# A change to a kernel

A Trainium2 kernel in raw Bass. Each change is traced through the code before it is run; then its result is given, and at the end why.

## The inputs

From the reference program:

~~~python
kernel_name = 'mk_prb_d2_jaxref_r8_d7b606'
~~~

The reference program's inputs, by name, type and shape:

~~~text
L0_attn_x: float32 [16, 512, 128]
L0_attn_wq: float32 [128, 128]
L0_attn_bq: float32 [128]
L0_attn_wk: float32 [32, 128]
L0_attn_bk: float32 [32]
L0_attn_wv: float32 [32, 128]
L0_attn_bv: float32 [32]
L0_attn_wo: float32 [128, 128]
L0_attn_bo: float32 [128]
L0_ffn_norm1_w: float32 [128]
L0_ffn_norm2_w: float32 [128]
L0_ffn_Wq: float32 [128, 128]
L0_ffn_Wdkv: float32 [64, 128]
L0_ffn_Wuk: float32 [128, 64]
L0_ffn_Wuv: float32 [128, 64]
L0_ffn_Wo: float32 [128, 128]
L0_ffn_ln_g: float32 [64]
L0_ffn_ln_b: float32 [64]
L0_ffn_gate_w: float32 [4, 128]
L0_ffn_gate_b: float32 [4]
L0_ffn_W1: float32 [4, 512, 128]
L0_ffn_b1: float32 [4, 512]
L0_ffn_W2: float32 [4, 128, 512]
L0_ffn_b2: float32 [4, 128]
L1_attn_Wq: float32 [128, 128]
L1_attn_bq: float32 [128]
L1_attn_Wk: float32 [128, 8]
L1_attn_bk: float32 [8]
L1_attn_Wv: float32 [128, 8]
L1_attn_bv: float32 [8]
L1_attn_Wo: float32 [128, 128]
L1_attn_bo: float32 [128]
L1_ffn_w_gate: int32 [384, 128]
L1_ffn_w_up: int32 [384, 128]
L1_ffn_w_down: int32 [128, 384]
~~~

## The kernel

This version passes the check below. Parts that the changes do not touch are left out, as marked.

~~~python
from contextlib import ExitStack
import numpy as np
import concourse.bass as bass
# ... lines 4 to 9 stand in the diff
AX = mybir.AxisListType
P = 128
BATCH, SEQ, D = 16, 512, 128
TILES = SEQ // P
HEADS, HD = 16, 8
GROUP = 4
GROUPS = HEADS // GROUP
VW = 32
KV0 = 4
LATENT = 64
EXPERTS, HIDDEN = 4, 512
HCH = HIDDEN // P
FF1 = 384
FCH = FF1 // P
# ... lines 24 to 36 stand in the diff
_at = 0
for _n, _w in (("a_wq", 128), ("a_wk", KCH["A"]), ("a_wv", 32), ("a_wo", 128),
               ("m_wq", 128), ("m_wqs", 128), ("m_wdkv", LATENT), ("m_wo", 128), ("gate", EXPERTS),
               ("b_wq", 128), ("b_wk", KCH["B"]), ("b_wv", HD), ("b_wo", 128)):
# ... lines 41 to 47 left out
for _n, _w in (("a_bv", 32), ("a_bo", 128), ("gate_b", EXPERTS), ("b2", EXPERTS * D), ("b_bv", HD), ("b_bo", 128)):
    RCOLS[_n] = (_at, _at + _w)
    _at += _w
RN = _at
PERIOD = 12
START = {"M": 3.0, "A": 7.0, "B": 23.0}
# ... lines 54 to 62 stand in the diff
    def put(t, name, *args):
        out.append((t + LEAD, len(out), name, args))
    def packs(t, s):
        for r in range(PRODUCTS):
            put(t + 0.35 + 0.09 * r, "pack", s, r)
    put(-0.9, "x_load")
# ... lines 69 to 86 left out
    packs(3.523, "ak")
    put(3.472, "a_v")
    for a in "MAB":
# ... lines 90 to 101 stand in the diff
            e = s + LAG + g + 1.188
            put(e, "out_copy", a, g)
            put(e + 0.183, "out_turn", a, g)
    for a in "MAB":
        e = START[a] + LAG + 3 + 1.188 + 0.183 + 0.149
# ... lines 107 to 143 left out
def ordered(late={}):
    rows = ((t + late.get(name, 0.0), order, name, args) for t, order, name, args in stages())
# ... lines 146 to 164 left out
def kernel_program(nc, x, w_all, w_lat, v_all, r_all, w1, w2, wi_up, wi_down, rope, out):
# ... lines 166 to 170 left out
    with ctx:
        def sb(name, shape, dt=F32):
            return ctx.enter_context(nc.sbuf_tensor(name, shape, dt))
        def pb(name):
            return ctx.enter_context(nc.psum_tensor(name, [P, 512], F32))
        def sem(name):
            return ctx.enter_context(nc.semaphore(name))
# ... lines 178 to 181 left out
        w1s = sb("w1s", [P, EXPERTS * HIDDEN])
        w2s = sb("w2s", [P, EXPERTS, HCH, D])
        wgu = sb("wgu", [P, 2 * FF1])
# ... lines 185 to 190 stand in the diff
        bn = sb("bn", [P, 2, TILES, 6])
        mv = sb("mv", [P, 2, TILES, 2])
        sq = sb("sq", [P, 7, TILES])
# ... lines 194 to 207 left out
        latT = sb("latT", [P, SEQ])
        lbn = sb("lbn", [P, TILES, 6])
        lmv = sb("lmv", [P, TILES, 2])
        lsq = sb("lsq", [P, 2, TILES])
        rope_s = sb("rope_s", [P, SEQ])
# ... lines 213 to 225 stand in the diff
        rc = sb("rc", [P, 2, 16])
        otok = sb("otok", [P, TILES, D])
        oT = sb("oT", [P, SEQ])
# ... lines 229 to 236 left out
        hid = sb("hid", [P, NH, SEQ])
# ... lines 238 to 240 left out
        s1 = s2 = misc = bank
        pv = [pb(f"pv_{i}") for i in range(NPV)]
# ... lines 243 to 250 stand in the diff
                ("xr_T", 1), ("xn_T", 1), ("r2_T", 1), ("x1_T", 1),
                ("mq_ps", 2), ("mk_ps", 2), ("rope_dve", 4), ("mq_full", 1), ("mk_full", 1),
# ... lines 253 to 265 left out
        for s in ("mq", "mk", "aq", "ak", "bq", "bk"):
            declare(f"{s}_split", PARTS)
            declare(f"{s}_packed", 16 * PRODUCTS)
        for a in "MBA":
            declare(f"{a}_s1_ps", 64)
            declare(f"{a}_s1_read", 64)
# ... lines 272 to 278 stand in the diff
            declare(f"{a}_osb", GROUPS)
            declare(f"{a}_ot_ps", GROUPS)
            declare(f"{a}_rc", GROUPS)
            declare(f"{a}_otok", GROUPS)
            declare(f"{a}_oT_ps", 1)
            declare(f"{a}_oT", 1)
            declare(f"{a}_o_ps", 1)
        declare("M_masked", GROUPS * CAUSAL_UNITS)
        class At:
# ... lines 288 to 291 left out
            def prev(self):
                return At(self.i, self.o + 1, self.times)
        def total(b, name, k=None):
            per = PER[name]
            k = per if k is None else k
            return (b.i - b.o) * per + k if isinstance(b.i, int) else b.times[per] + (k - b.o * per)
        names = [0]
        def in_register(eng, b, name, k=None):
            if isinstance(b.i, int):
                return total(b, name, k)
            per = PER[name]
            names[0] += 1
            with eng.register(f"value_{names[0]}") as value:
                eng.reg_add(value, b.times[per], (per if k is None else k) - b.o * per)
            return value
        def last_user(b, turn, key, name, k, eng=None):
            was = turn.get(key)
            turn[key] = (name, k, b.o)
            if was is None:
                return []
            n, kk, o = was
            at = At(b.i, o, b.times)
            return [(sig[n], total(at, n, kk) if eng is None else in_register(eng, at, n, kk))]
        def walk(eng, steps, turns, table=table):
            def iteration(i, times=None):
                for t in turns:
                    for key in t:
                        n, k, o = t[key]
                        t[key] = (n, k, o + 1)
                for _, _, name, args, o in table:
                    if name in steps and not (isinstance(i, int) and not 0 <= i - o < BATCH):
                        steps[name](At(i, o, times), *args)
            for i in range(LAST + 1):
                iteration(i)
            before = [dict(t) for t in turns]
            with eng.Fori(LAST + 1, BATCH) as i:
                times = {}
                with ExitStack() as held:
                    for per in sorted(set(PER.values())):
                        count = held.enter_context(eng.register(f"times_{per}_{eng.engine.name}"))
                        eng.reg_mul(count, i, per)
                        times[per] = eng.snap(count, donate=True, min_val=(LAST + 1) * per, max_val=BATCH * per)
                    iteration(i, times)
            assert before == [dict(t) for t in turns]
            for i in range(BATCH, BATCH + LAST):
                iteration(i)
        SPARE, SLOT, BANK, BANK2 = {}, {}, {}, {}
        for _, _, name, args, _ in table:
# ... lines 340 to 353 left out
        def spread(ap, n):
            return ap.unsqueeze(2).broadcast_to([ap.shape[0], ap.shape[1], n])
        def four(ap):
            return ap.rearrange("p (t d) -> p t d", t=TILES)
        def causal_parts(u):
            kind, h = divmod(u, GROUP)
            if kind == 0:
# ... lines 361 to 390 stand in the diff
                sp.dma_start(wi[:, 2 * FF1:3 * FF1], wi_down).then_inc(ld_int, 16)
            def batch(ap, b):
# ... lines 393 to 396 left out
            def x_load(b):
# ... lines 398 to 407 left out
                    load_rest()
            def shift_turn(b, a, g):
# ... lines 410 to 424 stand in the diff
                    value = in_register(sp, b, f"{s}_split")
                    sp.wait_ge(setup_pool, 1)
                    sp.wait_ge(sig[f"{s}_split"], value)
                    if not b.first:
                        value = in_register(sp, b.prev, f"{a}_s2_ps")
                        sp.wait_ge(setup_pool, 1)
                        sp.wait_ge(sig[f"{a}_s2_ps"], value)
                    if not b.first:
# ... lines 433 to 445 stand in the diff
                    value = in_register(sp, b, "y_ready")
# ... lines 447 to 453 stand in the diff
        def _(pe):
            banks = {}
            pe.wait_ge(ld_w, 16 * 5)
            pe.wait_ge(setup_pool, 1)
            turn_bank, turn_pv = {}, {}
            def misc_bank(b, name, k):
                m = SPARE[name, k]
                for s_last, value in last_user(b, turn_bank, m, name, k):
                    pe.wait_ge(s_last, value)
                return misc[m]
            def turns4(dst, src, name):
                for t in range(TILES):
                    ins = pe.transpose(dst[:, P * t:P * t + P], src[:, t, :], ident[:])
                ins.then_inc(sig[name], 1)
            def turn(b, what):
                src, ready, done = {"xr": (factored, "xr_ready", "xr_T"), "xn": (xn, "xn_ready", "xn_T"),
# ... lines 470 to 479 left out
            def m_lat(b):
                pe.wait_ge(sig["xr_T"], total(b, "xr_T"))
                m = misc_bank(b, "lat_copied", 1)
                for t in range(TILES):
                    ins = pe.matmul(m[:, LATENT * t:LATENT * t + LATENT], xrT[:, P * t:P * t + P], wc("m_wdkv"),
                                    start=True, stop=True)
                ins.then_inc(sig["lat_ps"], 1)
            def m_lat_turn(b):
# ... lines 488 to 491 left out
                for t in range(TILES):
                    ins = pe.transpose(m[0:LATENT, P * t:P * t + P], latn[:, t, :], ident[:])
                ins.then_inc(sig["latT_ps"], 1)
# ... lines 495 to 498 left out
            def values(b, src, weight, width, done, name):
                m = misc_bank(b, done, 1)
                for t in range(TILES):
                    ins = pe.matmul(m[:, width * t:width * t + width], src[:, P * t:P * t + P], weight,
                                    start=True, stop=True)
                ins.then_inc(sig[name], 1)
# ... lines 505 to 520 left out
            def score_max(b, a, g, u):
# ... lines 522 to 524 left out
                    pe.wait_ge(sig[f"{low}q_packed"], total(b, f"{low}q_packed"))
                    pe.wait_ge(sig[f"{low}k_packed"], total(b, f"{low}k_packed"))
                t, h = u // GROUP, GROUP * g + u % GROUP
# ... lines 528 to 553 stand in the diff
                pe.wait_ge(sig[probabilities], total(b, probabilities, UNITS2[a] * g + end))
                if g == 0 and r == 0:
                    values_in = f"{a.lower()}v_ready"
                    pe.wait_ge(sig[values_in], total(b, values_in))
                if r == 0:
                    for s_last, value in last_user(b, turn_pv, g % NPV, f"{a}_osb", g + 1):
                        pe.wait_ge(s_last, value)
                parts = [(u, *part) for u in range(first, end) for part in unit_parts(a, u)]
                for u, hh, c, col, q in sorted(parts, key=lambda part: (part[2], part[1])):
                    ins = pe.matmul(pv[g % NPV][32 * hh:32 * hh + VW, SEQ - q:SEQ],
                                    vv[a][:, c, KHEAD[a](GROUP * g + hh), :], probs[:, SLOT[a, g, u], col:col + q],
                                    start=(c == 0), stop=last_in_head(a, u, c), tile_position=(0, 32 * hh))
                ins.then_inc(sig[f"{a}_pv"], 1)
            def out_turn(b, a, g):
                m = misc_bank(b, f"{a}_otok", g + 1)
                pe.wait_ge(sig[f"{a}_osb"], total(b, f"{a}_osb", g + 1))
                for t in range(TILES):
                    ins = pe.transpose(m[:, P * t:P * t + P], osb[:, g % 2, P * t:P * t + P], ident[:])
                ins.then_inc(sig[f"{a}_ot_ps"], 1)
# ... lines 573 to 576 left out
            def o_proj(b, a):
                m = misc_bank(b, {"M": "x2_ready", "A": "gqa_added", "B": "y_ready"}[a], 1)
                pe.wait_ge(sig[f"{a}_oT"], total(b, f"{a}_oT"))
                for t in range(TILES):
                    ins = pe.matmul(m[:, P * t:P * t + P], oT[:, P * t:P * t + P], wc(f"{a.lower()}_wo"),
                                    start=True, stop=True)
                ins.then_inc(sig[f"{a}_o_ps"], 1)
            def gate(b):
                m = misc_bank(b, "logits", 1)
                pe.wait_ge(sig["r2_T"], total(b, "r2_T"))
                for t in range(TILES):
                    ins = pe.matmul(m[:, EXPERTS * t:EXPERTS * t + EXPERTS], r2T[:, P * t:P * t + P], wc("gate"),
                                    start=True, stop=True)
                ins.then_inc(sig["gate_ps"], 1)
            def up(b, e, c):
                n = HCH * e + c
                if b.first and n == 0:
                    pe.wait_ge(ld_moe, 16 * 2)
                m = misc_bank(b, "hid_act" if n % 2 else "hid_dve", n // 2 + 1)
                pe.matmul(m[:], w1s[:, P * n:P * n + P], r2T[:], start=True, stop=True).then_inc(sig["up_ps"], 1)
            def down(b, e, half):
# ... lines 598 to 600 left out
                for t in range(2 * half, 2 * half + 2):
                    for c in range(HCH):
                        ins = pe.matmul(m[:, P * (t % 2):P * (t % 2) + P],
                                        hid[:, (HCH * e + c) % NH, P * t:P * t + P], w2s[:, e, c, :],
                                        start=(c == 0), stop=(c == HCH - 1))
                ins.then_inc(sig["down_ps"], 1)
            def ff_up(b, c):
                if b.first and c == 0:
                    pe.wait_ge(setup_dve, 3)
# ... lines 610 to 612 left out
            def ff_down(b):
                m = misc_bank(b, "res_b", 1)
                pe.wait_ge(sig["ff_hid"], total(b, "ff_hid"))
                for t in range(TILES):
                    for c in range(FCH):
                        ins = pe.matmul(m[:, P * t:P * t + P], hf[:, c, P * t:P * t + P], wd[:, c, :],
                                        start=(c == 0), stop=(c == FCH - 1))
                ins.then_inc(sig["ffd_ps"], 1)
            steps = dict(turn=turn, m_q=m_q, m_lat=m_lat, m_lat_turn=m_lat_turn, m_k=m_k, m_v=m_v,
                         a_q=a_q, a_k=a_k, a_v=a_v, b_q=b_q, b_k=b_k, b_v=b_v, score_max=score_max,
                         shift_turn=shift_turn, score_exp=score_exp, probs_v=probs_v, out_turn=out_turn,
                         o_turn=o_turn, o_proj=o_proj, gate=gate, up=up, down=down, ff_up=ff_up, ff_down=ff_down)
            walk(pe, steps, [turn_bank, turn_pv])
# ... lines 626 to 633 stand in the diff
            def stats(b, src, bns, mvs, chain, done):
                for t in range(TILES):
                    ins = v.bn_stats(bns[:, t, :], src[:, t, :])
                ins.then_inc(sig[chain], 1)
                value = in_register(v, b, chain)
                v.wait_ge(setup_pool, 1)
                v.wait_ge(sig[chain], value)
                for t in range(TILES):
                    ins = v.bn_aggr(mvs[:, t, :], bns[:, t, :])
                ins.then_inc(sig[done], 1)
            def x_norm(b):
                v.wait_ge(sig["x_loaded"], total(b, "x_loaded"))
                if not b.first:
                    v.wait_ge(sig["x_rstd"], total(b.prev, "x_rstd"))
                stats(b, xs, bn[:, 0], mv[:, 0], "x_bn", "x_stats")
            def normed(dst, src, mvs, rstd, name):
                for t in range(TILES):
                    ins = v.tensor_scalar(dst[:, t, :], src[:, t, :], mvs[:, t, 0:1], rstd[:, t:t + 1],
                                          ALU.subtract, ALU.mult)
                ins.then_inc(sig[name], 1)
            def x_scaled(b):
                v.wait_ge(sig["x_rstd"], total(b, "x_rstd"))
                if not b.first:
                    v.wait_ge(sig["turned_xn"], total(b.prev, "turned_xn"))
                if not b.first:
                    v.wait_ge(sig["xr_ready"], total(b.prev, "xr_ready"))
                if not b.first:
                    v.wait_ge(sig["x2_ready"], total(b.prev, "x2_ready"))
# ... lines 662 to 665 left out
            def x1_scaled(b):
                v.wait_ge(sig["x1_rstd"], total(b, "x1_rstd"))
                for s_last, value in last_user(b, turn_factored, 0, "turned_x1", 1):
                    v.wait_ge(s_last, value)
                normed(factored, acc, l1mv, sq1[:, 1], "x1n_ready")
            def rope_mul(b, s, first, factor):
                for s_last, value in last_user(b, turn_full, s[1], f"{s}_split", PARTS):
                    v.wait_ge(s_last, value)
                for j, dst in enumerate((full[s[1]], rope_s)):
                    v.wait_ge(sig[f"{s}_ps"], total(b, f"{s}_ps", j + 1))
                    if j:
                        for s_last, value in last_user(b, turn_full, "rope_s", f"{s}_full", 1):
                            v.wait_ge(s_last, value)
# ... lines 679 to 685 left out
            def m_lat(b):
                v.wait_ge(sig["lat_ps"], total(b, "lat_ps"))
                if not b.first:
                    v.wait_ge(sig["latn_ready"], total(b.prev, "latn_ready"))
                v.tensor_copy(lat[:].rearrange("p t n -> p (t n)"),
                                     misc[SPARE["lat_copied", 1]][:, 0:TILES * LATENT]).then_inc(sig["lat_copied"], 1)
                v.wait_ge(sig["lat_copied"], total(b, "lat_copied"))
                if not b.first:
                    v.wait_ge(sig["lat_rstd"], total(b.prev, "lat_rstd"))
                stats(b, lat, lbn, lmv, "lat_bn", "lat_stats")
            def m_lat_turn(b):
                v.wait_ge(sig["lat_rstd"], total(b, "lat_rstd"))
                if not b.first:
                    v.wait_ge(sig["latT_ps"], total(b.prev, "latT_ps"))
                normed(latn, lat, lmv, lsq[:, 1], "latn_ready")
                v.wait_ge(sig["latT_ps"], total(b, "latT_ps"))
                if not b.first:
                    v.wait_ge(sig["mv_ps"], total(b.prev, "mv_ps"))
# ... lines 704 to 706 left out
            def query(b, s, ps, bias):
                v.wait_ge(sig[ps], total(b, ps, 1))
                for s_last, value in last_user(b, turn_full, s[1], f"{s}_split", PARTS):
                    v.wait_ge(s_last, value)
                v.tensor_scalar(full[s[1]][:], misc[SPARE[f"{s}_full", 1]][:], vcol(bias), SCALE,
                                       ALU.add, ALU.mult).then_inc(sig[f"{s}_full"], 1)
            def key(b, s, ps, bias, n):
                v.wait_ge(sig[ps], total(b, ps, 2))
                for s_last, value in last_user(b, turn_full, s[1], f"{s}_split", PARTS):
                    v.wait_ge(s_last, value)
                v.tensor_scalar(full[s[1]][0:n, :], misc[SPARE[f"{s}_full", 1]][0:n, :], vcol(bias, n), None,
                                       ALU.add).then_inc(sig[f"{s}_full"], 1)
            def value(b, a, ps, bias, done):
                n = kh[a]
                v.wait_ge(sig[ps], total(b, ps, 3))
                if not b.first:
                    v.wait_ge(sig[f"{a}_pv"], total(b.prev, f"{a}_pv"))
                src = misc[SPARE[done, 1]][:, 0:TILES * n * HD].rearrange("p (t h d) -> p t h d", t=TILES, d=HD)
                bv = rowv(bias).rearrange("p (h d) -> p h d", d=HD).unsqueeze(1).broadcast_to([P, TILES, n, HD])
                v.tensor_tensor(vv[a][:, :, :, 0:HD], src, bv, ALU.add).then_inc(sig[done], 1)
# ... lines 727 to 733 stand in the diff
                if a != "M":
                    v.wait_ge(sig[f"{a}_s1_ps"], total(b, f"{a}_s1_ps", n + 1))
                    v.tensor_reduce(mx[:, g % 2, at:at + 1], s1[BANK[a, g, u]][:], AX.X, ALU.max) \
                        .then_inc(sig[f"{a}_s1_read"], 1)
                else:
                    value = in_register(v, b, "M_s1_ps", n + 1)
                    v.wait_ge(setup_pool, 1)
                    v.wait_ge(sig["M_s1_ps"], value)
                    keys, bank = P * (t + 1), s1[BANK[a, g, u]]
                    v.tensor_tensor_reduce(bank[:, 0:keys], bank[:, 0:keys], mask[:, SEQ - keys:SEQ], 1.0, LOWEST,
                                           ALU.add, ALU.max, mx[:, g % 2, at:at + 1]).then_inc(sig["M_s1_read"], 1)
            def out_turn(b, a, g):
# ... lines 746 to 748 left out
                v.reciprocal(r, m[:, :, :, HD]).then_inc(sig[f"{a}_rc"], 1)
                v.wait_ge(sig[f"{a}_rc"], total(b, f"{a}_rc", g + 1))
                if g == 0:
                    for s_last, value in last_user(b, turn_otok, 0, f"{a}_oT_ps", 1):
                        v.wait_ge(s_last, value)
                dst = otok[:, :, GROUP * HD * g:GROUP * HD * (g + 1)].rearrange("p t (h d) -> p t h d", h=GROUP)
# ... lines 755 to 757 left out
            def o_proj(b, a):
                v.wait_ge(sig[f"{a}_o_ps"], total(b, f"{a}_o_ps"))
                if a == "M":
                    if not b.first:
                        v.wait_ge(sig["r2_ready"], total(b.prev, "r2_ready"))
                    if not b.first:
                        v.wait_ge(sig["acc_base"], total(b.prev, "acc_base", 1))
# ... lines 765 to 792 left out
                v.tensor_reduce(lmax[:], lg[:], AX.X, ALU.max).then_inc(sig["top"], 1)
# ... lines 794 to 808 left out
            def down(b, e, half):
# ... lines 810 to 815 left out
                for j in range(2):
                    t = 2 * half + j
                    ins = v.scalar_tensor_tensor(out=acc[:, t, :], in0=m[:, P * j:P * j + P],
# ... lines 819 to 840 left out
            steps = dict(x_norm=x_norm, x_scaled=x_scaled, x1_scaled=x1_scaled, x2_scaled=x2_scaled,
# ... lines 842 to 849 left out
                         score_max=score_max, out_turn=out_turn, o_proj=o_proj,
# ... lines 851 to 855 left out
        def _(act):
            turn_probs, turn_osb, turn_oT, turn_nmT, turn_factored = {}, {}, {}, {}, {}
            act.wait_ge(ld_w, 16 * 5)
            act.wait_ge(setup_pool, 1)
            def turn(b, what):
                dst = {"xn": xnT, "x1": x1T, "xr": xrT, "r2": r2T}[what]
                act.wait_ge(sig["turned_" + what], total(b, "turned_" + what))
                for reader in {"xn": ("a_ps",), "x1": ("b_ps", "ff_ps"),
                               "xr": ("mq_ps", "lat_ps"), "r2": ("up_ps",)}[what]:
                    if not b.first:
                        act.wait_ge(sig[reader], total(b.prev, reader))
                src = misc[SPARE[what + "_T", 1]][:]
                if what in ("xr", "r2"):
                    ins = act.activation(dst[:], src, ACT.Identity, scale=vcol("norm1" if what == "xr" else "norm2"))
                else:
                    ins = act.activation(dst[:], src, ACT.Copy)
                ins.then_inc(sig[what + "_T"], 1)
            def scaled(src, factor, name):
                for t in range(TILES):
                    ins = act.activation(factored[:, t, :], src[:, t, :], ACT.Copy, scale=factor[:, t:t + 1])
                ins.then_inc(sig[name], 1)
            def x_scaled(b):
                act.wait_ge(sig["xn_ready"], total(b, "xn_ready"))
                for s_last, value in last_user(b, turn_factored, 0, "turned_xr", 1):
                    act.wait_ge(s_last, value)
                scaled(xn, sq[:, 6], "xr_ready")
            def x2_scaled(b):
                act.wait_ge(sig["x2_rstd"], total(b, "x2_rstd"))
                for s_last, value in last_user(b, turn_factored, 0, "turned_r2", 1):
                    act.wait_ge(s_last, value)
                scaled(x2, sq2[:, 3], "r2_ready")
            def x1_scaled(b):
                last_user(b, turn_factored, 0, "turned_x1", 1)
            def m_v(b):
                act.wait_ge(sig["mv_ps"], total(b, "mv_ps"))
                if not b.first:
                    act.wait_ge(sig["M_pv"], total(b.prev, "M_pv"))
                dst = vv["M"][:].rearrange("p t h c -> p (t h) c")[:, :, 0:HD]
                act.activation(dst, misc[SPARE["mv_ready", 1]][:].rearrange("p (n d) -> p n d", d=HD),
                                      ACT.Copy).then_inc(sig["mv_ready"], 1)
            def shift_turn(b, a, g):
# ... lines 897 to 903 stand in the diff
                act.wait_ge(sig[f"{a}_s2_ps"], total(b, f"{a}_s2_ps", n + 1))
                slot = SLOT[a, g, u]
# ... lines 906 to 912 stand in the diff
                    act.wait_ge(s_last, value)
                act.activation(osb[:, g % 2, :], pv[g % NPV][:], ACT.Copy).then_inc(sig[f"{a}_osb"], 1)
            def o_turn(b, a):
                act.wait_ge(sig[f"{a}_oT_ps"], total(b, f"{a}_oT_ps"))
                for s_last, value in last_user(b, turn_oT, 0, f"{a}_o_ps", 1):
                    act.wait_ge(s_last, value)
                act.activation(oT[:], misc[SPARE[f"{a}_oT", 1]][:], ACT.Copy).then_inc(sig[f"{a}_oT"], 1)
            def up(b, e, c):
# ... lines 921 to 923 left out
                if b.first and n == 1:
                    act.wait_ge(setup_dve, 3)
                if not b.first and n == 1:
                    act.wait_ge(sig["ffd_ps"], total(b.prev, "ffd_ps"))
# ... lines 928 to 938 left out
            walk(act, dict(turn=turn, x_scaled=x_scaled, x2_scaled=x2_scaled, x1_scaled=x1_scaled,
                           m_v=m_v, shift_turn=shift_turn,
                           score_exp=score_exp, out_copy=out_copy, o_turn=o_turn, up=up,
                           ff_up=ff_up), [turn_probs, turn_osb, turn_oT, turn_nmT, turn_factored])
        @block.gpsimd
        def _(pool):
            turn_nms, turn_parts = {}, {}
            done = [0]
            def link(ins):
# ... lines 948 to 969 stand in the diff
                pool.wait_ge(setup_pool, 1)
                pool.wait_ge(sig[name], value)
            def power(dst, src):
                return pool.tensor_tensor(dst, src, half_neg[:], ALU.pow)
            def x_norm(b):
                value = in_register(pool, b, "x_stats")
# ... lines 976 to 1011 left out
            def split(b, s):
# ... lines 1013 to 1017 left out
                for s_last, value in last_user(b, turn_parts, s[1], f"{s}_packed", 16 * PRODUCTS, pool):
                    pool.wait_ge(setup_pool, 1)
                    pool.wait_ge(s_last, value)
                chain(b, f"{s}_split", 1, pool.tensor_scalar(p[0:n, 0, :], f, 1.0, 0.0, ALU.mult, ALU.add))
                pool.tensor_tensor(p[0:n, 1, :], f, p[0:n, 0, :].bitcast(F32), ALU.subtract).then_inc(sig[f"{s}_split"], 1)
            def shift_split(b, a, g):
                value = in_register(pool, b, f"{a}_s1_read", 16 * (g + 1))
                pool.wait_ge(setup_pool, 1)
                pool.wait_ge(sig[f"{a}_s1_read"], value)
# ... lines 1027 to 1036 stand in the diff
                n = UNITS2[a] * g + u
                value = in_register(pool, b, "M_exp", n + 1)
                pool.wait_ge(setup_pool, 1)
                pool.wait_ge(sig["M_exp"], value)
                p = probs[:, SLOT[a, g, u], :]
                kind = u // GROUP
                if kind == 0:
                    v, pattern = p[:, 0:P], [[1, P]]
# ... lines 1045 to 1051 stand in the diff
                value = in_register(pool, b, "x2_ready")
                pool.wait_ge(setup_pool, 1)
                pool.wait_ge(sig["x2_ready"], value)
                value = in_register(pool, b, "res0_ready")
# ... lines 1056 to 1116 left out
            walk(pool, dict(x_norm=x_norm, m_lat=m_lat, m_q=lambda b: rotated(b, "mq", 2),
                            m_k=lambda b: rotated(b, "mk", 4), split=split, shift_split=shift_split,
                            score_exp=score_exp, x2_norm=x2_norm, gate=gate, add_b2=add_b2,
                            x1_norm=x1_norm), [turn_nms, turn_parts],
                 ordered({"x_norm": 0.1, "x1_norm": 0.15, "x2_norm": 0.042, "m_lat": 0.1, "gate": 0.1,
                          "m_q": 0.05, "m_k": 0.05}))
def kernel(**inputs):
    import concourse.bacc as bacc
# ... lines 1125 to 1133 stand in the diff
        return a["L0_ffn_" + n]
    def l1(n):
        return a["L1_attn_" + n]
    cols = {"a_wq": attn("wq").T[:, q_at], "a_wk": attn("wk").T[:, k_at["A"]], "a_wv": attn("wv").T,
# ... lines 1138 to 1144 left out
    for n, src in (("a_bq", attn("bq")[q_at]), ("a_bk", attn("bk")[k_at["A"]]), ("norm1", ffn("norm1_w")), ("norm2", ffn("norm2_w")),
                   ("ln_g", ffn("ln_g")), ("ln_b", ffn("ln_b")), ("b_bq", l1("bq")[q_at]), ("b_bk", l1("bk")[k_at["B"]])):
        v_all[:len(src), VCOLS[n]] = src
    v_all[:, VCOLS["b1"]:] = ffn("b1").reshape(EXPERTS * HCH, P).T
    rows = {"a_bv": attn("bv"), "a_bo": attn("bo"), "gate_b": ffn("gate_b"), "b2": ffn("b2").reshape(-1),
# ... lines 1150 to 1155 left out
    half = HD // 2
# ... lines 1157 to 1164 left out
    for name, arr in (("x", attn("x")), ("w_all", w_all), ("w_lat", w_lat), ("v_all", v_all), ("r_all", r_all),
# ... lines 1166 to 1168 left out
        args.append(nc.dram_tensor(name, arr.shape, mybir.dt.from_np(arr.dtype), kind="ExternalInput").ap())
    args.append(nc.dram_tensor("out", (BATCH, SEQ, D), F32, kind="ExternalOutput").ap())
# ... lines 1171 to 1173 left out
~~~

## The check

Each version is built for the chip and then run in the instruction-level simulator with its race detector on. The run must end, and the outputs must be finite and agree with the reference within bounds. A version can fail by a data race, a semaphore race, a deadlock, NaN or inf, wrong values, a read of memory that it has not written, or a refusal by the build. The simulator fills memory that was never written with NaN and refuses most reads of bytes that still belong to an earlier tile.

## Change 1, to the kernel above

~~~diff
--- before.py
+++ after.py
@@ -4,6 +4,7 @@
 from concourse import mybir
 F32 = mybir.dt.float32
 F32R = mybir.dt.float32r
+BF16 = mybir.dt.bfloat16
 I32 = mybir.dt.int32
 ALU = mybir.AluOpType
 ACT = mybir.ActivationFunctionType
@@ -24,13 +25,11 @@
 SCALE = float(HD) ** -0.5
 PARTS = 2
 PRODUCTS = PARTS * PARTS
-HALF = P // 2
-SHIFT = 60
-ROWS1 = SHIFT
-ROWS2 = SHIFT + 2
-SLOTS = HEADS // 2
-KSLOTS = {"M": SLOTS, "A": KV0, "B": 1}
-KCH = {a: 2 * HD * n for a, n in KSLOTS.items()}
+TILE = P // GROUP
+SPARTS = 2
+SROW = TILE // SPARTS
+KSLOTS = {"M": GROUPS, "A": GROUPS, "B": 1}
+KCH = {a: P // PRODUCTS * n for a, n in KSLOTS.items()}
 LOWEST = -3.0e38
 MASKED = -1.0e30
 WCOLS = {}
@@ -54,9 +53,10 @@
 BANKS, NPV = 7, 1
 LEAD = 1.0
 LAG = 1.936
-CAUSAL_UNITS = 10
+S1_AT = 0.0
+CAUSAL_UNITS = 12
 UNITS2 = {"M": CAUSAL_UNITS, "A": 16, "B": 16}
-CLUSTERS = {"M": ((0, 4), (4, 8), (8, 10)), "A": ((0, 4), (4, 8), (8, 12), (12, 16)),
+CLUSTERS = {"M": ((0, 4), (4, 8), (8, 12)), "A": ((0, 4), (4, 8), (8, 12), (12, 16)),
             "B": ((0, 4), (4, 8), (8, 12), (12, 16))}
 def stages():
     out = []
@@ -90,12 +90,12 @@
         s = START[a]
         for g in range(GROUPS):
             for u in range(16):
-                put(s + g + u // 2 / 8 + 0.0313, "score_max", a, g, u)
+                put(s + g + u // 4 / 4 + S1_AT, "score_max", a, g, u)
             put(s + g + 1.15, "shift_split", a, g)
             put(s + g + 1.45, "shift_turn", a, g)
             n = UNITS2[a]
             for u in range(n):
-                put(s + LAG + g + (u // 2 * 2 + 0.5) / n, "score_exp", a, g, u)
+                put(s + LAG + g + (u // 4 * 4 + 0.5) / n, "score_exp", a, g, u)
             for r, (_, last) in enumerate(CLUSTERS[a]):
                 late = (3.5 if a == "M" else 2.7) * n / 16
                 put(s + LAG + g + (last - 0.5 + late) / n, "probs_v", a, g, r)
@@ -185,6 +185,7 @@
         wd = sb("wd", [P, FCH, D])
         rot = sb("rot", [P, 2, SEQ])
         ident = sb("ident", [P, P])
+        identb = sb("identb", [P, P], BF16)
         mask = sb("mask", [P, SEQ])
         half_neg = sb("half_neg", [P, TILES])
         xs = sb("xs", [P, TILES, D])
@@ -213,13 +214,14 @@
         full = {s: sb(f"full_{s}", [P, SEQ]) for s in "qk"}
         rest = sb("rest", [P, SEQ])
         parts = {s: sb(f"parts_{s}", [P, PARTS, SEQ], F32R) for s in "qk"}
-        qp = {a: sb(f"qp_{a}", [P, SLOTS, SEQ], F32R) for a in "MBA"}
+        qp = {a: sb(f"qp_{a}", [P, GROUPS, SEQ], F32R) for a in "MBA"}
         kp = {a: sb(f"kp_{a}", [P, KSLOTS[a], SEQ], F32R) for a in "MBA"}
         vv = {a: sb(f"vv_{a}", [P, TILES, kh[a], VW]) for a in "MBA"}
         mx = sb("mx", [P, 2, 16])
-        minus = sb("minus", [2, SEQ], F32R)
-        nms = sb("nms", [P, 2, 2, 2, 8], F32R)
-        nmT = sb("nmT", [32, 2, P], F32R)
+        shift = {a: sb(f"shift_{a}", [P, 2, SEQ], BF16) for a in "MBA"}
+        minus = sb("minus", [P, P], BF16)
+        nms = sb("nms", [P, 2, GROUP, SPARTS, TILES], BF16)
+        nmT = sb("nmT", [GROUP * SPARTS * TILES, 2, P], BF16)
         NPR = 8
         probs = sb("probs", [P, NPR, SEQ])
         osb = sb("osb", [P, 2, SEQ])
@@ -243,8 +245,8 @@
         sig, PER = {}, {}
         def declare(name, per):
             sig[name], PER[name] = sem(name), per
-        ld_w, ld_moe, ld_int, zeroed_dve, zeroed_pool, minus_set, setup_dve, setup_pool, pool_chain = (
-            sem(n) for n in ("ld_w", "ld_moe", "ld_int", "zeroed_dve", "zeroed_pool", "minus_set", "setup_dve", "setup_pool", "pool_chain"))
+        ld_w, ld_moe, ld_int, minus_set, setup_dve, setup_pool, pool_chain = (
+            sem(n) for n in ("ld_w", "ld_moe", "ld_int", "minus_set", "setup_dve", "setup_pool", "pool_chain"))
         for name, per in (
                 ("x_loaded", 16), ("x_bn", 1), ("x_stats", 1), ("x_rstd", 7), ("xn_ready", 1), ("xr_ready", 1),
                 ("res0_ready", 1), ("turned_xr", 1), ("turned_xn", 1), ("turned_r2", 1), ("turned_x1", 1),
@@ -272,7 +274,7 @@
             declare(f"{a}_nms", 2 * GROUPS)
             declare(f"{a}_nmT_ps", GROUPS)
             declare(f"{a}_nmT", GROUPS)
-            declare(f"{a}_shift", 32 * GROUPS)
+            declare(f"{a}_shift", 16 * GROUPS)
             declare(f"{a}_s2_ps", GROUPS * UNITS2[a])
             declare(f"{a}_exp", GROUPS * UNITS2[a])
             declare(f"{a}_pv", GROUPS * len(CLUSTERS[a]))
@@ -361,30 +363,24 @@
                 return [(h, 0, 0, 512)]
             if kind == 1:
                 return [(h, 1, 0, 384), (h, 3, 384, 128)]
-            return [(h, 2, 0, 256), (h + 2, 2, 256, 256)]
+            return [(h, 2, 0, 256)]
         def unit_parts(a, u):
             return causal_parts(u) if a == "M" else [(u % GROUP, u // GROUP, 0, SEQ)]
         def last_in_head(a, u, c):
             return c == (2 if a == "M" else TILES - 1)
         KHEAD = {"M": lambda h: h, "A": lambda h: h // (HEADS // KV0), "B": lambda h: 0}
-        KSLOT = {"M": lambda h: h // 2, "A": lambda h: h // (HEADS // KV0), "B": lambda h: 0}
-        def q_rows(a, h, rows):
-            return qp[a][HALF * (h % 2):HALF * (h % 2) + rows, h // 2, :]
-        def k_rows(a, h, rows):
-            return kp[a][HALF * (h % 2):HALF * (h % 2) + rows, KSLOT[a](h), :]
+        def q_rows(a, h):
+            return qp[a][TILE * (h % GROUP):TILE * (h % GROUP) + TILE, h // GROUP, :]
+        def k_rows(a, h):
+            return kp[a][TILE * (h % GROUP):TILE * (h % GROUP) + TILE, h // GROUP if a != "B" else 0, :]
         @block.sync
         def _(sp):
+            turn_shift = {}
             for dst, src in ((w, w_all), (wl, w_lat), (vec, v_all), (rot, rope)):
                 sp.dma_start(dst[:], src).then_inc(ld_w, 16)
             sp.dma_start(row[:], r_all.partition_broadcast(P)).then_inc(ld_w, 16)
             def load_rest():
                 sp.wait_ge(setup_pool, 1)
-                sp.wait_ge(zeroed_dve, 4)
-                for a in "MAB":
-                    for first in (SHIFT, HALF + SHIFT):
-                        sp.dma_start(kp[a][first:first + 2].bitcast(F32),
-                                     minus[:].bitcast(F32).unsqueeze(1).broadcast_to([2, KSLOTS[a], SEQ])) \
-                            .then_inc(minus_set, 16)
                 for dst, src in ((w1s, w1), (w2s, w2)):
                     sp.dma_start(dst[:], src).then_inc(ld_moe, 16)
                 sp.dma_start(wi[:, 0:2 * FF1], wi_up).then_inc(ld_int, 16)
@@ -410,15 +406,12 @@
                 value = in_register(sp, b, f"{a}_nmT", g + 1)
                 sp.wait_ge(setup_pool, 1)
                 sp.wait_ge(sig[f"{a}_nmT"], value)
-                if g == 0:
-                    if not b.first:
-                        value = in_register(sp, b.prev, f"{a}_s2_ps")
-                        sp.wait_ge(setup_pool, 1)
-                        sp.wait_ge(sig[f"{a}_s2_ps"], value)
-                for half in range(2):
-                    first = HALF * half + SHIFT
-                    sp.dma_start(qp[a][first:first + 2, 2 * g:2 * g + 2, :].bitcast(F32),
-                                 nmT[16 * half:16 * half + 16, g % 2, :].bitcast(F32)).then_inc(sig[f"{a}_shift"], 16)
+                for s_last, value in last_user(b, turn_shift, (a, g % 2), f"{a}_s2_ps", UNITS2[a] * (g + 1), sp):
+                    sp.wait_ge(setup_pool, 1)
+                    sp.wait_ge(s_last, value)
+                if b.first and a == "M" and g == 0:
+                    sp.wait_ge(minus_set, 4)
+                sp.dma_start(shift[a][0:P:SROW, g % 2, :], nmT[:, g % 2, :]).then_inc(sig[f"{a}_shift"], 16)
             def pack(b, s, r):
                 a, is_q = s[0].upper(), s[1] == "q"
                 if r == 0:
@@ -433,13 +426,10 @@
                         value = in_register(sp, b.prev, f"{a}_s1_ps")
                         sp.wait_ge(setup_pool, 1)
                         sp.wait_ge(sig[f"{a}_s1_ps"], value)
-                    if b.first and s == "mq":
-                        sp.wait_ge(zeroed_pool, 2)
-                        sp.wait_ge(minus_set, 16 * 6)
                 if is_q:
-                    dst, src = qp[a][r:P:8], parts["q"][:, r // PARTS, :]
+                    dst, src = qp[a][r:P:PRODUCTS], parts["q"][:, r // PARTS, :]
                 else:
-                    dst, src = kp[a][r:P:8], parts["k"][0:KCH[a], r % PARTS, :]
+                    dst, src = kp[a][r:P:PRODUCTS], parts["k"][0:KCH[a], r % PARTS, :]
                 sp.dma_start(dst.bitcast(F32), src.bitcast(F32)).then_inc(sig[f"{s}_packed"], 16)
             def o_proj(b, a):
                 if a == "B":
@@ -447,7 +437,7 @@
                     sp.wait_ge(setup_pool, 1)
                     sp.wait_ge(sig["y_ready"], value)
                     sp.dma_start(batch(out, b), res1[:]).then_inc(sig["y_stored"], 16)
-            walk(sp, {"x_load": x_load, "shift_turn": shift_turn, "pack": pack, "o_proj": o_proj}, [],
+            walk(sp, {"x_load": x_load, "shift_turn": shift_turn, "pack": pack, "o_proj": o_proj}, [turn_shift],
                  ordered({"shift_turn": 0.03}))
             sp.wait_ge(sig["y_stored"], 16 * BATCH)
         @block.tensor
@@ -528,26 +518,40 @@
                 keys = P * (t + 1) if a == "M" else SEQ
                 for s_last, value in last_user(b, turn_bank, BANK[a, g, u], f"{a}_s1_read", n + 1):
                     pe.wait_ge(s_last, value)
-                pe.matmul(s1[BANK[a, g, u]][:, 0:keys], q_rows(a, h, ROWS1)[:, P * t:P * t + P],
-                          k_rows(a, h, ROWS1)[:, 0:keys], start=True, stop=True,
-                          tile_position=(HALF * (h % 2), 0)).then_inc(sig[f"{a}_s1_ps"], 1)
+                pe.matmul(s1[BANK[a, g, u]][:, 0:keys], q_rows(a, h)[:, P * t:P * t + P],
+                          k_rows(a, h)[:, 0:keys], start=True, stop=True,
+                          tile_position=(TILE * (h % GROUP), 0)).then_inc(sig[f"{a}_s1_ps"], 1)
             def shift_turn(b, a, g):
                 m = misc_bank(b, f"{a}_nmT", g + 1)
                 pe.wait_ge(sig[f"{a}_nms"], total(b, f"{a}_nms", 2 * g + 2))
-                pe.transpose(m[0:32, 0:P], nms[:, g % 2].bitcast(F32).rearrange("p f s n -> p (f s n)"), ident[:]) \
-                    .then_inc(sig[f"{a}_nmT_ps"], 1)
+                pe.transpose(m[:].bitcast(BF16)[0:GROUP * SPARTS * TILES, 0:P],
+                             nms[:, g % 2].rearrange("p j s t -> p (j s t)"), identb[:]).then_inc(sig[f"{a}_nmT_ps"], 1)
             def score_exp(b, a, g, u):
-                n = UNITS2[a] * g + u
-                if u == 0:
-                    pe.wait_ge(sig[f"{a}_shift"], total(b, f"{a}_shift", 32 * (g + 1)))
-                for s_last, value in last_user(b, turn_bank, BANK2[a, g, u], f"{a}_exp", n + 1):
-                    pe.wait_ge(s_last, value)
-                for hh, c, col, q in unit_parts(a, u):
-                    h = GROUP * g + hh
-                    ins = pe.matmul(s2[BANK2[a, g, u]][:, col:col + q], k_rows(a, h, ROWS2)[:, P * c:P * c + P],
-                                    q_rows(a, h, ROWS2)[:, SEQ - q:SEQ], start=True, stop=True,
-                                    tile_position=(HALF * (h % 2), 0))
-                ins.then_inc(sig[f"{a}_s2_ps"], 1)
+                if u % GROUP:
+                    return
+                units = range(u, u + GROUP)
+                for v in units:
+                    bank2 = BANK2[a, g, v]
+                    for s_last, value in last_user(b, turn_bank, bank2, f"{a}_exp", UNITS2[a] * g + v + 1):
+                        pe.wait_ge(s_last, value)
+                parts_of = len(unit_parts(a, u))
+                for part in range(parts_of):
+                    for v in units:
+                        hh, c, col, q = unit_parts(a, v)[part]
+                        h = GROUP * g + hh
+                        pe.matmul(s2[BANK2[a, g, v]][:, col:col + q], k_rows(a, h)[:, P * c:P * c + P],
+                                  q_rows(a, h)[:, SEQ - q:SEQ], start=True, stop=False,
+                                  tile_position=(TILE * hh, 0))
+                    if u == 0:
+                        pe.wait_ge(sig[f"{a}_shift"], total(b, f"{a}_shift", 16 * (g + 1)))
+                    for v in units:
+                        hh, c, col, q = unit_parts(a, v)[part]
+                        rows = slice(TILE * hh, TILE * hh + TILE)
+                        ins = pe.matmul(s2[BANK2[a, g, v]][:, col:col + q], minus[rows, :],
+                                        shift[a][rows, g % 2, SEQ - q:SEQ], start=False, stop=True,
+                                        tile_position=(TILE * hh, 0))
+                        if part == parts_of - 1:
+                            ins.then_inc(sig[f"{a}_s2_ps"], 1)
             def probs_v(b, a, g, r):
                 first, end = CLUSTERS[a][r]
                 probabilities = "M_masked" if a == "M" else f"{a}_exp"
@@ -626,8 +630,9 @@
         @block.vector
         def _(v):
             turn_mx, turn_full, turn_otok, turn_factored = {}, {}, {}, {}
-            for dst in (kp["M"], qp["M"], kp["A"], kp["B"]):
-                v.memset(dst[:].bitcast(F32), 0.0).then_inc(zeroed_dve, 1)
+            v.memset(minus[:], -1.0).then_inc(minus_set, 1)
+            for a in "MAB":
+                v.memset(shift[a][:], 0.0).then_inc(minus_set, 1)
             v.memset(half_neg[:], -0.5).then_inc(setup_dve, 1)
             v.wait_ge(ld_w, 16 * 5)
             v.wait_ge(setup_pool, 1)
@@ -727,7 +732,7 @@
             def score_max(b, a, g, u):
                 n = 16 * g + u
                 t, j = u // GROUP, u % GROUP
-                at = 8 * (j % 2) + TILES * (j // 2) + t
+                at = TILES * j + t
                 if u == 0:
                     for s_last, value in last_user(b, turn_mx, g % 2, f"{a}_nms", 2 * g + 2):
                         v.wait_ge(s_last, value)
@@ -897,7 +902,8 @@
                 for s_last, value in last_user(b, turn_nmT, g % 2, f"{a}_shift", 32 * (g + 1)):
                     act.wait_ge(s_last, value)
                 act.wait_ge(sig[f"{a}_nmT_ps"], total(b, f"{a}_nmT_ps", g + 1))
-                act.activation(nmT[:, g % 2, :], misc[SPARE[f"{a}_nmT", g + 1]][0:32, 0:P],
+                act.activation(nmT[:, g % 2, :],
+                               misc[SPARE[f"{a}_nmT", g + 1]][:].bitcast(BF16)[0:GROUP * SPARTS * TILES, 0:P],
                                ACT.Copy).then_inc(sig[f"{a}_nmT"], 1)
             def score_exp(b, a, g, u):
                 n = UNITS2[a] * g + u
@@ -906,7 +912,8 @@
                 r = [u < end for _, end in CLUSTERS[a]].index(True)
                 for s_last, value in last_user(b, turn_probs, slot, f"{a}_pv", len(CLUSTERS[a]) * g + r + 1):
                     act.wait_ge(s_last, value)
-                act.activation(probs[:, slot, :], s2[BANK2[a, g, u]][:], ACT.Exp).then_inc(sig[f"{a}_exp"], 1)
+                width = sum(q for _, _, _, q in unit_parts(a, u))
+                act.activation(probs[:, slot, 0:width], s2[BANK2[a, g, u]][:, 0:width], ACT.Exp).then_inc(sig[f"{a}_exp"], 1)
             def out_copy(b, a, g):
                 act.wait_ge(sig[f"{a}_pv"], total(b, f"{a}_pv", len(CLUSTERS[a]) * (g + 1)))
                 for s_last, value in last_user(b, turn_osb, g % 2, f"{a}_ot_ps", g + 1):
@@ -948,22 +955,20 @@
                 done[0] += 1
                 ins.then_inc(pool_chain, 1)
                 pool.wait_ge(pool_chain, done[0])
-            link(pool.memset(ident[:], 0.0))
-            link(pool.affine_select(out=ident[:], in_=ident[:], compare_op=ALU.not_equal, fill=1.0, base=0,
-                                    pattern=[[-1, P]], channel_multiplier=1))
+            for m in (ident, identb):
+                link(pool.memset(m[:], 0.0))
+                link(pool.affine_select(out=m[:], in_=m[:], compare_op=ALU.not_equal, fill=1.0, base=0,
+                                        pattern=[[-1, P]], channel_multiplier=1))
             link(pool.memset(mask[:], 0.0))
             link(pool.affine_select(out=mask[:, SEQ - P:SEQ], in_=mask[:, SEQ - P:SEQ], compare_op=ALU.is_ge,
                                     fill=MASKED, base=0, pattern=[[-1, P]], channel_multiplier=1))
             link(pool.memset(latT[:], 0.0))
-            link(pool.memset(minus[:].bitcast(F32), -1.0))
             for a in "MBA":
                 link(pool.memset(vv[a][:], 0.0))
                 link(pool.memset(vv[a][:, :, :, HD:HD + 1], 1.0))
             pool.wait_ge(setup_dve, 1)
             pool.wait_ge(ld_w, 16 * 5)
             pool.memset(seen[:], 0.0).then_inc(setup_pool, 1)
-            for a in "AB":
-                pool.memset(qp[a][:].bitcast(F32), 0.0).then_inc(zeroed_pool, 1)
             def chain(b, name, k, ins):
                 ins.then_inc(sig[name], 1)
                 value = in_register(pool, b, name, k)
@@ -1027,10 +1032,10 @@
                 for s_last, value in last_user(b, turn_nms, g % 2, f"{a}_nmT_ps", g + 1, pool):
                     pool.wait_ge(setup_pool, 1)
                     pool.wait_ge(s_last, value)
-                top = mx[:, g % 2, :].rearrange("p (f n) -> p f n", f=2)
-                first, rest_of = (nms[:, g % 2, :, s, :] for s in range(2))
+                top = mx[:, g % 2, :].rearrange("p (j t) -> p j t", j=GROUP)
+                first, rest_of = (nms[:, g % 2, :, s, :] for s in range(SPARTS))
                 chain(b, f"{a}_nms", 2 * g + 1, pool.tensor_scalar(first, top, 1.0, 0.0, ALU.mult, ALU.add))
-                pool.tensor_tensor(rest_of, top, first.bitcast(F32), ALU.subtract).then_inc(sig[f"{a}_nms"], 1)
+                pool.tensor_tensor(rest_of, top, first, ALU.subtract).then_inc(sig[f"{a}_nms"], 1)
             def score_exp(b, a, g, u):
                 if a != "M":
                     return
@@ -1045,7 +1050,7 @@
                 elif kind == 1:
                     v, pattern = p.rearrange("p (n q) -> p n q", q=P)[:, 0:4:3, :], [[0, 2], [1, P]]
                 else:
-                    v, pattern = p.rearrange("p (n q) -> p n q", q=P)[:, 0:4:2, :], [[0, 2], [1, P]]
+                    v, pattern = p[:, 0:P], [[1, P]]
                 pool.affine_select(out=v, in_=v, compare_op=ALU.is_ge, fill=0.0, base=0, pattern=pattern,
                                           channel_multiplier=-1).then_inc(sig["M_masked"], 1)
             def x2_norm(b):
@@ -1125,9 +1130,9 @@
     from concourse.bass_utils import run_bass_kernel_spmd
     a = {n: np.asarray(v) for n, v in inputs.items()}
     swap = np.arange(D) ^ (HD // 2)
-    row_of = np.arange(P)
-    q_at = HD * (2 * (row_of % SLOTS) + row_of // HALF) + row_of // SLOTS % HD
-    k_at = {a: HD * (np.arange(KCH[a]) % KSLOTS[a]) + np.arange(KCH[a]) // KSLOTS[a] % HD for a in "AB"}
+    x_of, g_of = np.arange(P) // GROUPS, np.arange(P) % GROUPS
+    q_at = HD * (GROUP * g_of + x_of // HD) + x_of % HD
+    k_at = {"A": HD * g_of + x_of % HD, "B": np.arange(KCH["B"]) % HD}
     def attn(n):
         return a["L0_attn_" + n]
     def ffn(n):
~~~

### Trace

1. Hunks, in order.
- BF16 constant; `TILE` = 32, `SPARTS` = 2, `SROW` = 16; `KSLOTS` 4/4/1 and `KCH` 128/128/32.
- `CAUSAL_UNITS` 12, M clusters (0,4),(4,8),(8,12); `score_max` and `score_exp` put in fours.
- `identb`, `shift`, `minus`, `nms`, `nmT` in bf16; `qp` has 4 slots.
- `zeroed_dve` and `zeroed_pool` go; `{a}_shift` is declared 16 * GROUPS instead of 32 * GROUPS.
- `causal_parts` kind 2, `q_rows`, `k_rows`.
- SP: the minus DMAs go; one shift DMA per group; pack stride 4.
- PE: row tiles of 32, bf16 transpose, scores in fours with a second accumulating matmul.
- DVE: memsets of `minus` and `shift`, the `at` index. ACT: nmT source, exp width. Pool: `identb`, the nms split, the kind 2 mask. Host: `q_at`, `k_at`.

2. Packing. `qp[a][r:P:PRODUCTS]` names partitions r, r+4, ..., which is 32 partitions x 4 slots x 512. The source is 128 x 512, an equal number of elements. Source row 4x+g goes to partition 4x+r, slot g. Tile j holds x = 8j..8j+7, and `q_at = HD * (GROUP * g_of + x_of // HD) + x_of % HD` makes that head 4g+j. For B, 32 source rows fill 32 partitions per r, and `np.arange(KCH["B"]) % HD` repeats the one head in every tile. Does removing the zeroing leave NaN rows? Four values of r times 32 partitions cover all 128, so the removed zeros have no reader. Closed by `range(PRODUCTS)` in `packs`.

3. Maxima. `at = TILES * j + t` is read as `"p (j t) -> p j t"`, which agrees. `nms` per slot is 4 x 2 x 4 = 32 columns, so the transpose gives 32 rows, and `nmT` has 32 partitions. A transpose writes the input dtype uncast to PSUM, and the Trainium skill's PSUM page says a transpose of 2-byte elements fills aligned words when the output is unit step, even and 4-byte aligned; 128 columns from 0 are so. `identb` is written by the Pool before `setup_pool`, which PE awaits.

4. Shift DMA. `shift[a][0:P:SROW, g % 2, :]` is 8 partitions x 512 and the source is 32 x 128, 4096 elements each. Row (j,s,t) column p goes to partition 16(2j+s), column 128t+p. The old shift DMA also had unlike shapes with equal counts (2 x 2 x 512 from 16 x 128). Other rows of `shift` are zero by the DVE memsets, and row sums against `minus` give -(first + rest). The bf16 rounding of the maximum is common to all keys of a query, so softmax cancels it.

5. Is the memset of `minus` ordered before PE? DVE makes 1 + 3 increments of `minus_set`; SP runs `sp.wait_ge(minus_set, 4)` before M's first shift DMA, and PE waits for `M_shift` before using `minus`. Ordered, for A and B as well through the same chain.

6. Scores in fours. `if u % GROUP: return` leaves u = 0, 4, 8 (and 12). Each emits four units and four increments of `s2_ps` on the last part, so M makes 12 per group and A/B 16, which agree with `GROUPS * UNITS2[a]`. For M kind 1, the two parts use columns 0:384 and 384:512 of one bank. The second part's `start=True` clears the bank's bits after the first part's group has stopped, so nothing of it is lost. Whether the four units' banks differ depends on the omitted lines 340 to 353, so nothing is concluded there.

7. Exp width is 512, 512, 256 for kinds 0, 1, 2, all written by the parts. The kind 2 mask `p[:, 0:P]` is the diagonal of c = 2. Clusters cover 12 units and c == 2 comes last. Consistent.

8. Now the counting of `{a}_shift`. The increments are one DMA of 16 per group: after groups 0, 1, 2, 3 of batch 0, `M_shift` is 16, 32, 48, 64. PE waits `16 * (g + 1)`, which agrees. ACT still reads `last_user(b, turn_nmT, g % 2, f"{a}_shift", 32 * (g + 1))`. Does this disagree harmfully?

9. Run ACT's `shift_turn` by hand for M, batch 0. `last_user` stores the current entry and returns the wait for the stored earlier one.
- g = 0: key 0 is empty, no wait; stores 32.
- g = 1: key 1 is empty, no wait; stores 64.
- g = 2: key 0 holds ("M_shift", 32, o). Wait for 32. Groups 0 and 1 have DMAs that need nothing of group 2, so 32 arrives. It over-waits by one group, but passes.
- g = 3: key 1 holds ("M_shift", 64, o). `total` gives (i - o) * 64 + 64 = 64 for i - o = 0.

The M stages stand at 4.45, 5.45, 6.45 and 7.45 plus LEAD, so all have one offset under a period of 12, and A's start comes afterwards at 8.45. B's interleaved stages are skipped on the first iteration because `0 <= i - o < BATCH` fails. No other user of key 1 falls between g = 1 and g = 3.

10. Who supplies the 64? Before group 3's DMA, `M_shift` can be at most 48. That DMA waits `in_register(sp, b, f"{a}_nmT", g + 1)`, i.e. `M_nmT` >= 4. The fourth `M_nmT` increment is the ACT copy that stands behind the wait for 64. ACT waits for SP's DMA and SP waits for ACT's copy: a cycle. No other printed line increments `M_shift`, and earlier batches contribute nothing because this is the first.

11. Can something fail earlier? Before group 3, the M path needs packs, maxima, nms and shifts of groups 0 to 2. SP's `turn_shift` at g = 2 waits `M_s2_ps` >= 12, which PE gives from group 0. The new engine operands checked above (bf16 transpose, 32-row tiles at 0/32/64/96) are legal. Operand mixing of fp32r and bf16 matmuls into one fp32 bank is separate instructions, and the PSUM page puts the sum there in fp32. No earlier fault is visible.

12. Forecast. The stale `32 * (g + 1)` is certain on every schedule: the first batch's layer M, group 3, stops ACT for ever, then SP, PE and the rest. The unseen bank table is only a possible matter. The version is expected to deadlock.

Verdict before the run: it deadlocks (chance of passing: 3 in 100).

### Result

The version deadlocked.

~~~text
DeadlockException: Deadlock detected!
simulate(): machine quiescent with 10 timeline(s) still parked — deadlock:
  Core 0: SP waits for ACT, ACT waits for SP.
  The program has branches, so an instruction said to be still to come may never run.
  Core 0: SP is stuck at I-102 (EventSemaphore, just before kernel.py:414): M_nmT (Sem192) is 3 and must be >= 4. ACT I-11573 (Activation, kernel.py:905) would add 1, but comes 1 instruction after I-11572, where ACT is stuck; 12 more instructions would add to it.
  Core 0: ACT is stuck at I-11572 (EventSemaphore, just before kernel.py:905): M_shift (Sem193) is 48 and must be >= 64. SP I-103 (DMACopy, kernel.py:414) would add 16, but comes 1 instruction after I-102, where SP is stuck; 12 more instructions would add to it.
  Core 0: DVE is stuck at I-8336 (TensorReduce, kernel.py:741): A_s1_ps (Sem220) is 12 and must be >= 13. PE I-1019 (Matmult, kernel.py:521) would add 1, but comes 9 instructions after I-1009, where PE is stuck; 243 more instructions would add to it.
  Core 0: PL is stuck at I-15213 (TensorScalarAffineSelect, kernel.py:1054): M_exp (Sem195) is 32 and must be >= 33. ACT I-11576 (Activation, kernel.py:916) would add 1, but comes 3 instructions 
~~~

## Trying a fix

Steps 8 to 10 found it: ACT, held at `M_shift` 48 of 64, and SP, held at `M_nmT` 3 of 4, are the cycle recounted there. ACT's `32 * (g + 1)` must become 16, like `declare` and PE's wait. No other printed line keeps the old factor.

~~~diff
--- before.py
+++ after.py
@@ -900,5 +900,5 @@
                                       ACT.Copy).then_inc(sig["mv_ready"], 1)
             def shift_turn(b, a, g):
-                for s_last, value in last_user(b, turn_nmT, g % 2, f"{a}_shift", 32 * (g + 1)):
+                for s_last, value in last_user(b, turn_nmT, g % 2, f"{a}_shift", 16 * (g + 1)):
                     act.wait_ge(s_last, value)
                 act.wait_ge(sig[f"{a}_nmT_ps"], total(b, f"{a}_nmT_ps", g + 1))
~~~

At g = 2 and g = 3 ACT now waits for 16 and 32, which the DMAs of groups 0 and 1 supply, so the cycle is gone. PE's own wait for `M_shift` precedes the next group's transpose by the printed stage times, so those counts should not race. The remaining risk is what the deadlock hid: the unprinted bank table, later batches and the accuracy of the bf16 shift. That risk looks small. Chance of passing: 86 in 100.

The patched version passed the check.

The run confirms that with `16 * (g + 1)` the cycle is gone and that the rest of change 1 passes the check, though no run tested its other hunks alone; the patched version was not run on a chip. The patch cures the fault: ACT waits for the DMA that last read the `nmT` slot, and nothing of the change is given up. No other printed line needs mending.

## Why change 1 failed

The rule comes from the code: a wait must not ask for more than the increments that can arrive without it. Before change 1, two shift DMAs per group gave 32, so ACT's multiplier was exact; one DMA halves the supply. A chip would be harmed too: the Trainium skill's page on hangs lists unsatisfiable semaphore waits as a cause of hangs. Not run there.

The trace in hindsight. The forecast before the first run was right, and steps 8 to 10 decided it. The message prints the counts of both waits; the multiplier 32 and the group number come from the code. Step 6 left the bank assignment open because the lines that fill `BANK2` are left out. The patched version, which differs only in ACT's multiplier, settles that doubt for the simulator only; a chip was not run. The trace named no second fault, and none showed.

To carry over. When a change alters how much a semaphore rises per group, recompute every wait on it, including values stored through a helper such as `last_user`, and test each reuse of a slot against the increments that can arrive without that wait.
